# A change to a kernel

A Trainium2 kernel in Tile for eight cores. Each change is traced through the code before it is run; then its result is given, and at the end why.

## The inputs

From the reference program:

~~~python
kernel_name = 'mk_decoder_postln_d1_seqx_r8_68d850'
~~~

The reference program's inputs, by name, type and shape, before any split over the cores:

~~~text
x: bfloat16 [64, 64, 128]
ctx_768: bfloat16 [64, 64, 96]
L0_attn_g1: bfloat16 [128]
L0_attn_Wq: bfloat16 [1024, 128]
L0_attn_Wkv: bfloat16 [128, 128]
L0_attn_Wout: bfloat16 [128, 1024]
L0_attn_g2: bfloat16 [128]
L0_xattn_Wq: bfloat16 [128, 1024]
L0_xattn_Wk: bfloat16 [96, 1024]
L0_xattn_Wv: bfloat16 [96, 1024]
L0_xattn_Wo: bfloat16 [1024, 128]
L0_xattn_bo: bfloat16 [128]
L0_ffn_Wr: bfloat16 [8, 128]
L0_ffn_br: bfloat16 [8]
L0_ffn_Wl1: bfloat16 [8, 128, 512]
L0_ffn_bl1: bfloat16 [8, 512]
L0_ffn_Wl2: bfloat16 [8, 256, 128]
L0_ffn_bl2: bfloat16 [8, 128]
L0_ffn_biases_N: bfloat16 [8]
~~~

## The kernel

This version passes the check below. Parts that the changes do not touch are left out, as marked.

~~~python
import numpy as np
import ml_dtypes
from contextlib import ExitStack
from concourse import mybir, bass
from concourse.kernels.custom_comms.mesh import tile_mesh_allgather_device
BF = mybir.dt.bfloat16
FH = mybir.dt.float16
F32 = mybir.dt.float32
AF = mybir.ActivationFunctionType
OP = mybir.AluOpType
AX = mybir.AxisListType
ET = mybir.EngineType
ALL = ("core_a", "core_b", "hbm")
G = 4
HP = 8
MASK = -30000.0
SC2 = 2.0 ** 20
NBANK = 7
ACTX = (1, 3, 5)
RPRIO = 200
SPLITS = ((0, 256), (256, 256))
PE, ACT, DVE, POOL = "PE", "ACT", "DVE", "POOL"
C_ID, C_MQ, C_SE, C_PQ, C_SQ, CW = 0, 128, 192, 704, 960, 1984
def input_shard_spec():
    return {
        "x": (ALL, None, None),
        "ctx_768": (ALL, None, None),
        "L0_xattn_Wq": (None, ALL),
        "L0_xattn_Wk": (None, ALL),
        "L0_xattn_Wv": (None, ALL),
        "L0_xattn_Wo": (ALL, None),
    }
def _consts():
    c = np.zeros((128, CW), np.float32)
    p = np.arange(128)
    h2 = p // 64
    c[:, 0:128] = np.eye(128)
    i64 = p % 64
    c[:, C_MQ:C_MQ + 64] = np.where(np.arange(64)[None, :] > i64[:, None], MASK, 0.0)
    c[:, C_SE:C_SE + 512] = (p % 32)[:, None] == (np.arange(512) // 64)[None, :]
    for t in range(8):
        c[:, C_PQ + 32 * t:C_PQ + 32 * t + 32] = (np.arange(32)[None, :] % 16) == 2 * t + h2[:, None]
        c[:, C_SQ + 128 * t:C_SQ + 128 * t + 128] = SC2 ** 0.5 * ((p[:, None] % 16) == 2 * t + h2[None, :])
    return c.astype(np.float16)
def _consts_bf():
    c = np.zeros((128, 257), np.float32)
    p = np.arange(128)
    c[:, 0:128] = np.eye(128)
    c[:, 128:256] = (p[:, None] // 64) == (p[None, :] // 64)
    c[:, 256] = -1.0 * ((p % 32) >= 16)
    return c.astype(ml_dtypes.bfloat16)
class Bank:
    def __init__(self, name, dt=F32, cls=None):
        self.name, self.dt, self.cls, self.users, self.left, self.t = name, dt, cls, 0, 0, None
    def __getitem__(self, k):
        return self.t[k]
class Lazy:
    def __init__(self, mk):
        self.mk, self.t = mk, None
    def __getitem__(self, k):
        if self.t is None:
            self.t = self.mk()
        return self.t[k]
class Plan:
    HOP, SAME = 0.2, 0.12
    FILL = 0.8
    RES = 0.3
    QUOTA = dict(pm=4, bg=2, pq=3, ffn=5)
    def __init__(self):
        self.ops = []
        self.writers = {}
    def load(self, key, t):
        self.writers.setdefault(key, []).append(("t", t))
    def op(self, engs, fn, r=(), w=(), banks=(), prio=None, lat=0.0):
        if isinstance(engs, tuple):
            engs = [engs]
        deps, t0 = [], 0.0
        for k in r:
            assert k in self.writers, k
            for x in self.writers[k]:
                if isinstance(x, tuple):
                    t0 = max(t0, x[1])
                else:
                    deps.append(x)
        i = len(self.ops)
        for b in banks:
            b.users += 1
        self.ops.append(dict(engs=engs, fn=fn, deps=deps, t0=t0, banks=banks, prio=i if prio is None else prio, lat=lat,
                             name=w[0] if w else ""))
        for k in w:
            self.writers.setdefault(k, []).append(i)
        return i
    def chain(self, eng, steps, r=(), w=(), banks=(), prio=None):
        i = None
        for n, (cost, fn) in enumerate(steps):
            last = n == len(steps) - 1
            key = f"chain{len(self.ops)}"
            i = self.op((eng, cost), lambda e, fn=fn: fn(), r=r, w=w if last else [key], banks=banks, prio=prio)
            r = [key]
        return i
    def run(self, alloc, warm):
        ops = self.ops
        free = {PE: 0.0, ACT: 0.0, DVE: 0.0, POOL: 0.0}
        banks = [0.0] * NBANK
        for o in ops:
            for b in o["banks"]:
                b.left = b.users
        end, eng_of = {}, {}
        held = dict.fromkeys(self.QUOTA, 0)
        todo = set(range(len(ops)))
        order = []
        while todo:
            cand = []
            for i in todo:
                o = ops[i]
                if any(d not in end for d in o["deps"]):
                    continue
                new = [b for b in o["banks"] if b.left == b.users]
                if len(new) > len(banks) or any(b.cls and held[b.cls] >= self.QUOTA[b.cls] for b in new):
                    continue
                bt = sorted(banks)[len(new) - 1] + self.HOP if new else 0.0
                opts = []
                for e, c in o["engs"]:
                    s = max([free[e], o["t0"], bt] + [end[d] + ((0.0 if e == PE else self.SAME) if eng_of[d] == e else self.HOP) for d in o["deps"]])
                    opts.append((round(s + (c - o["engs"][0][1]), 2), e, c, s))
                k, e, c, s = min(opts)
                cand.append(((k, o["prio"], i), i, e, c, s, new))
            best = min(cand)[:] if cand else None
            if best is not None:
                _, i, e, c, s, new = best
                for x in sorted(cand, key=lambda x: x[0][1:]):
                    if x[2] == e and x[0][1] < best[0][1] and x[4] < s + self.RES * c:
                        best = x
                        break
            assert best is not None, "out of banks"
            _, i, e, c, s, new = best
            todo.remove(i)
            o = ops[i]
            o["start"], o["eng"], o["cost"] = s, e, c
            free[e] = s + c
            end[i] = s + c + o["lat"]
            eng_of[i] = e
            banks.sort()
            for b in new:
                banks.pop(0)
                if b.cls:
                    held[b.cls] += 1
            for b in o["banks"]:
                b.left -= 1
                if b.left == 0:
                    banks.append(end[i])
                    if b.cls:
                        held[b.cls] -= 1
            order.append((i, e, new, s))
        last = 1.0
        for i, e, new, s in order:
            if e == PE:
                warm(int((s - last) * (self.FILL if s < 20.0 else 0.0) / 0.27))
                last = s + dict(ops[i]["engs"])[PE]
            for b in new:
                b.t = alloc(b)
            ops[i]["fn"](e)
        return max(end.values())
def pe_t(*cols):
    return 0.04 + sum(max(c, 64) for c in cols) / 1900.0
def kernel(tc, ins, outs):
    nc = tc.nc
    out = outs[0]
    groups = [list(range(8))]
    V, S, T, P = nc.vector, nc.scalar, nc.tensor, nc.gpsimd
    ENG = {PE: T, ACT: S, DVE: V, POOL: P}
    with ExitStack() as es:
        es.enter_context(nc.allow_low_precision(reason="16-bit operands"))
        cp = es.enter_context(tc.sbuf_pool(name="const", bufs=1))
        pb = es.enter_context(tc.psum_pool(name="pbig", bufs=NBANK))
        wk = es.enter_context(tc.sbuf_pool(name="work", bufs=8))
        pw_ = es.enter_context(tc.psum_pool(name="pwarm", bufs=1))
        wtile = cp.tile([128, 512], BF, name="wtile")
        V.memset(wtile[:], 0.0)
        wbank = pw_.tile([128, 512], F32, name="wbank")
        def warm(k):
            for _ in range(k):
                T.matmul(wbank[:], lhsT=wtile[:, 0:128], rhs=wtile[:], start=True, stop=True)
        pl = Plan()
        def alloc(b):
            return pb.tile([128, 512 if b.dt == F32 else 1024], b.dt, tag="bank", name=b.name)
        def sb_(name, shape, dt):
            return cp.tile(shape, dt, name=name)
        S.preload_act_table_set("natural_log_exp_and_others")
        xs = sb_("xs", [128, G, 128], BF)
        for hf in range(2):
# ... lines 192 to 198 left out
        ch = sb_("ch", [128, CW], FH)
        ident = sb_("ident", [128, 128], FH)
        nc.scalar.dma_start(out=ident[:], in_=cht[:, 0:128])
        ident = ident[:]
# ... lines 203 to 212 left out
        P.dma_start(out=xq[:], in_=ins["L0_xattn_Wq"][:, :])
        xkv = sb_("xkv", [96, 2, 128], BF)
        P.dma_start(out=xkv[:, 0, :], in_=ins["L0_xattn_Wk"][:, :])
        P.dma_start(out=xkv[:, 1, :], in_=ins["L0_xattn_Wv"][:, :])
        xo = sb_("xo", [128, 128], BF)
        P.dma_start(out=xo[:], in_=ins["L0_xattn_Wo"][:, :])
        nc.sync.dma_start(out=ch[:, 128:C_SQ], in_=cht[:, 128:C_SQ])
        nc.sync.dma_start(out=ch[:, C_SQ:CW], in_=cht[:, C_SQ:CW])
        maskq = ch[:, C_MQ:C_MQ + 64]
        ctx = sb_("ctx", [128, G, 96], BF)
        nc.sync.dma_start(out=ctx[:], in_=ins["ctx_768"].rearrange("b s d -> (b s) d").rearrange("(g p) d -> p g d", p=128))
        wo = sb_("wo", [128, 1024], BF)
        nc.sync.dma_start(out=wo[:], in_=ins["L0_attn_Wout"][:, :])
        g2b = sb_("g2b", [128, 128], BF)
        nc.sync.dma_start(out=g2b[:], in_=ins["L0_attn_g2"].rearrange("(a d) -> a d", a=1).to_broadcast([128, 128]))
        bnb = sb_("bnb", [128, 8], BF)
        nc.sync.dma_start(out=bnb[:], in_=ins["L0_ffn_biases_N"].rearrange("(a d) -> a d", a=1).to_broadcast([128, 8]))
        bor = sb_("bor", [1, 136], BF)
        nc.sync.dma_start(out=bor[:, 0:128], in_=ins["L0_xattn_bo"].rearrange("(a d) -> a d", a=1))
        nc.sync.dma_start(out=bor[:, 128:136], in_=ins["L0_ffn_br"].rearrange("(a d) -> a d", a=1))
        bl2 = sb_("bl2", [8, 128], BF)
        nc.sync.dma_start(out=bl2[:], in_=ins["L0_ffn_bl2"][:, :])
        w1 = sb_("w1", [128, 8, 512], BF)
        w1b = sb_("w1b", [128, 8, 512], BF)
        w1a = sb_("w1a", [128, 8, 512], FH)
        w2 = sb_("w2", [128, 8, 2, 128], BF)
        for key, t in dict(xs0=2.4, xs1=3.0, cb=2.7, idh=2.9, rows=4.6, wkv=3.0, wq0=3.8, wq1=4.4, xw=5.4, ch=5.0, csq=5.8, ctx=6.5, wo=7.3, vec=9.0,
                           w1=18.0, w2=21.0).items():
            pl.load(key, t)
        ones1 = sb_("ones1", [1, 128], BF)
        epst = sb_("epst", [128, 1], F32)
        half = sb_("half", [128, 4], F32)
        kbd = sb_("kbd", [128, 8, 2, 64], FH)
        vbd = sb_("vbd", [128, 8, 2, 64], FH)
        mineAB = sb_("mineAB", [128, 4, 128], FH)
        nm32 = sb_("nm32", [128, 16, 32], FH)
        P.memset(ones1[:], 1.0)
# ... lines 250 to 252 left out
        P.memset(half[:], -0.5)
        P.memset(mineAB[:], 0.0)
        P.memset(kbd[:], 0.0)
        P.memset(vbd[:], 0.0)
        P.memset(nm32[:], 0.0)
        pl.load("zero", 2.0)
        uid = [0]
        def tmp(shape, dt, nm="t"):
            uid[0] += 1
            return sb_(f"{nm}{uid[0]}", shape, dt)
        def rot(shape, dt, tag, bufs):
            return Lazy(lambda: wk.tile(shape, dt, tag=tag, name=tag, bufs=bufs))
        def copy(e, dst, src):
            if e == ACT:
                S.copy(dst, src)
            else:
                ENG[e].tensor_copy(dst, src)
        def rstd_op(var_fn, n, r, w):
            rs = tmp([128, n], F32, "rs")
            lv = tmp([128, n], F32, "lv")
            s1 = {ACT: lambda: S.activation(lv[:], var_fn(), AF.Ln, bias=epst[:]),
                  POOL: lambda: P.tensor_scalar(lv[:], var_fn(), 1e-5, None, OP.add)}
            s2 = {ACT: lambda: S.activation(rs[:], lv[:], AF.Exp, scale=-0.5),
                  POOL: lambda: P.tensor_tensor(rs[:], lv[:], half[:, 0:n], OP.pow)}
            return rs, lambda e, prio=None: pl.chain(e, [(0.19 if e == ACT else 0.18, s1[e]), (0.1 if e == ACT else 0.35 + 0.16 * n, s2[e])],
                                                     r=r, w=w, prio=prio)
        tab = []
# ... lines 280 to 304 left out
            def f(e):
                for j, g in enumerate(gs):
                    T.transpose(bk[:, 128 * j:128 * j + 128], xn[:, g, :], ident)
# ... lines 308 to 310 left out
        def prep_rows():
            bk = Bank("pr", BF)
            def f(e, bk=bk):
                T.transpose(bk[:, 0:41], rows[:], identb[0:41, 0:41])
            pl.op((PE, pe_t(64)), f, r=["rows", "cb"], w=["prows"], banks=[bk])
            def f(e, bk=bk):
                V.tensor_copy(colsf[:, 0:41], bk[:, 0:41])
                V.tensor_copy(wrT[:], bk[:, 33:41])
            pl.op((DVE, 0.25), f, r=["prows"], w=["colsf"], banks=[bk])
        def prep_weights():
            bk1 = Bank("pw", BF)
            def f(e):
                T.transpose(bk1[:, 128:256], wkv[:], identb)
            pl.op((PE, pe_t(128)), f, r=["wkv", "cb"], w=["pwkv"], banks=[bk1])
            def f(e):
                V.tensor_copy(wkvT[:, 0:2, :], bk1[:, 128:192].unsqueeze(1).to_broadcast([128, 2, 64]))
                V.tensor_copy(wkvT[:, 2, :], bk1[:, 192:256])
# ... lines 328 to 330 left out
                def f(e, bk2=bk2, k=k):
                    for t in range(4):
                        T.transpose(bk2[:, 128 * t:128 * t + 128], wq[:, 4 * k + t, :], identb)
# ... lines 334 to 355 left out
            def f(e):
                for a in range(2):
                    P.tensor_copy(xnD[:, bs, a, :], xnT[:, 256 * hf:256 * hf + 256].rearrange("p (b j) -> p b j", b=4))
            pl.op((POOL, 0.6), f, r=[f"xnT{hf}"], w=[f"xnD{hf}"])
            bk = Bank("pv")
            def f(e):
                for b in range(4):
                    T.matmul(bk[:, 64 * b:64 * b + 64], lhsT=xnD[:, 4 * hf + b].rearrange("p a j -> p (a j)"), rhs=wkvT[:, 2, :], start=True, stop=True)
# ... lines 364 to 368 left out
        def prep_q(hf):
            hs = slice(256 * hf, 256 * hf + 256)
            q2s = []
            for u in range(4):
                bq = Bank("pq", cls="pq")
                q2 = rot([128, 2, 256], BF, "q2s", 5)
                def f(e, u=u, bq=bq):
                    for i in range(2):
                        T.matmul(bq[:, 256 * i:256 * i + 256], lhsT=wqT[:, 2 * u + i, :], rhs=xnT[:, hs], start=True, stop=True)
                pl.op((PE, pe_t(256, 256)), f, r=[f"wqT{u // 2}", f"xnT{hf}"], w=[f"pq{hf}{u}"], banks=[bq])
                qv = lambda u=u: q_sb[:, 2 * u:2 * u + 2, hs]
                pl.op([(ACT, 0.48), (DVE, 0.6)], lambda e, bq=bq, qv=qv: copy(e, qv(), bq[:].rearrange("p (t i) -> p t i", t=2)),
                      r=[f"pq{hf}{u}"], w=[f"q{hf}"], banks=[bq])
                pl.op([(DVE, 0.34), (POOL, 1.1)], lambda e, qv=qv, q2=q2: ENG[e].tensor_tensor(q2[:], qv(), qv(), OP.mult),
                      r=[f"q{hf}"], w=[f"qq{hf}"])
                q2s.append(q2)
            pnq = Bank("pnq")
            qn = sb_(f"qn{hf}", [128, 64], F32)
            rqh = sb_(f"rqh{hf}", [128, 64], BF)
            rq = sb_(f"rq{hf}", [128, 64], BF)
            def f(e):
                for t in range(HP):
                    for b in range(4):
                        T.matmul(pnq[32 * b:32 * b + 32, 0:64], lhsT=ch[:, C_PQ + 32 * t:C_PQ + 32 * t + 32],
                                 rhs=q2s[t // 2][:, t % 2, 64 * b:64 * b + 64], start=(t == 0), stop=(t == HP - 1), tile_position=(0, 32 * b))
            pl.op((PE, pe_t(512)), f, r=[f"qq{hf}", "ch"], w=[f"pnq{hf}"], banks=[pnq])
            pl.op((DVE, 0.13), lambda e: V.tensor_scalar(qn[:], pnq[:, 0:64], 1e-24, None, OP.max), r=[f"pnq{hf}"], w=[f"qm{hf}"], banks=[pnq])
            tab.append(pl.chain(ACT, [(0.14, lambda: S.activation(qn[:], qn[:], AF.Ln, scale=SC2)),
                                      (0.14, lambda: S.activation(qn[:], qn[:], AF.Exp, scale=-0.5))], r=[f"qm{hf}"], w=[f"qn{hf}"]))
            pl.chain(DVE, [(0.1, lambda: V.tensor_copy(rqh[:], qn[:])),
                           (0.2, lambda: V.scalar_tensor_tensor(rq[:], rqh[:], cneg[:], qn[:], OP.mult, OP.add))],
                     r=[f"qn{hf}", "cneg"], w=[f"rq{hf}"])
            pRs = [Bank("pRq") for b in range(4)]
            def f(e):
                for t in range(HP):
                    for b in range(4):
                        r = slice(32 * b, 32 * b + 32)
                        T.matmul(pRs[b][:, 64 * t:64 * t + 64], lhsT=ch[r, C_SQ + 128 * t:C_SQ + 128 * t + 128],
                                 rhs=rq[r, :], start=True, stop=True, tile_position=(32 * b, 0))
            pl.op((PE, pe_t(600)), f, r=[f"rq{hf}", "csq"], w=[f"pRq{hf}"], banks=pRs)
            for b in range(4):
                def f(e, b=b):
                    sl = (slice(None), slice(None), slice(256 * hf + 64 * b, 256 * hf + 64 * b + 64))
                    V.tensor_tensor(qh[sl], q_sb[sl], pRs[b][:].rearrange("p (t i) -> p t i", t=HP), OP.mult)
# ... lines 413 to 417 left out
        AB = sb_("AB", [128, 8, 512], FH)
        bk = Bank("pt", BF)
        def f(e, bk=bk):
            T.transpose(bk[:, 0:128], xq[:], identb)
            T.transpose(bk[:, 128:224], xkv[:, 0, :], identb[0:96, 0:96])
            T.transpose(bk[:, 256:352], xkv[:, 1, :], identb[0:96, 0:96])
        pl.op((PE, pe_t(128, 96, 96)), f, r=["xw", "cb"], w=["pt"], banks=[bk], prio=903)
        def f(e, bk=bk):
            copy(e, xT[:, 0, :], bk[:, 0:128])
            copy(e, xT[:, 1:3, 0:96], bk[:, 128:384].rearrange("p (a c) -> p a c", a=2)[:, :, 0:96])
        pl.op([(ACT, 0.45), (DVE, 0.35)], f, r=["pt"], w=["xT"], banks=[bk], prio=904)
        bks = [Bank("pab0"), Bank("pab1")]
        def f(e, bks=bks):
            for h in range(2):
                r = slice(64 * h, 64 * h + 64)
                T.matmul(bks[h][0:96, 0:128], lhsT=xT[r, 1, 0:96], rhs=xT[r, 0, :], start=True, stop=True)
                T.matmul(bks[h][0:96, 128:256], lhsT=xT[r, 2, 0:96], rhs=xo[r, :], start=True, stop=True)
        pl.op((PE, pe_t(512)), f, r=["xT", "xw"], w=["pab"], banks=bks, prio=905)
        def f(e, bks=bks):
            for h in range(2):
                V.tensor_scalar(mineAB[0:96, h, :], bks[h][0:96, 0:128], 0.125, None, OP.mult)
                V.tensor_copy(mineAB[0:96, 2 + h, :], bks[h][0:96, 128:256])
        pl.op((DVE, 0.85), f, r=["pab", "zero"], w=["mineAB"], banks=bks, prio=906)
        pl.op((POOL, 2.0), lambda e: tile_mesh_allgather_device(tc, AB[:], mineAB[:].rearrange("p a f -> p (a f)"), "R p f -> S p R f", replica_groups=groups),
              r=["mineAB"], w=["AB"], prio=907, lat=4.0)
        def f(e):
            P.memset(w1[:, 0, 0:1], 0.0)
            P.memset(w2[:, 0, 0, 0:1], 0.0)
            P.memset(w1b[96:128, :, :], 0.0)
            nc.sync.dma_start(out=w1[0:127, :, :], in_=ins["L0_ffn_Wl1"].rearrange("n d h -> d n h")[0:127])
            nc.sync.dma_start(out=w1[127:128, :, :], in_=ins["L0_ffn_bl1"].rearrange("(a n) h -> a n h", a=1))
            nc.sync.dma_start(out=w1b[0:127, :, :], in_=ins["L0_ffn_Wl1"].rearrange("n d h -> d n h")[127:128].to_broadcast([127, 8, 512]))
            nc.sync.dma_start(out=w2[:], in_=ins["L0_ffn_Wl2"].rearrange("n (c p) d -> p n c d", p=128))
        pl.op((POOL, 3.5), f, r=["mineAB"], prio=908)
        for x in range(8):
            pl.op((POOL, 1.0), lambda e, x=x: P.tensor_tensor(w1a[:, x, :], w1[:, x, :], w1b[:, x, :], OP.subtract), r=["w1"], w=[f"w1a{x}"],
                  prio=1600 + x)
        woT = sb_("woT", [128, HP, 128], BF)
        for k in range(2):
            bk = Bank("pwo", BF)
            def f(e, bk=bk, k=k):
                for t in range(4):
                    T.transpose(bk[:, 128 * t:128 * t + 128], wo[:, 512 * k + 128 * t:512 * k + 128 * t + 128], identb)
            pl.op((PE, pe_t(512)), f, r=["wo", "cb"], w=[f"pwo{k}"], banks=[bk], prio=1500)
            pl.op([(DVE, 0.35), (ACT, 0.5)], lambda e, bk=bk, k=k: copy(e, woT[:, 4 * k:4 * k + 4, :].rearrange("p t f -> p (t f)"), bk[:, 0:512]),
                  r=[f"pwo{k}"], w=["woT"], banks=[bk], prio=1500)
        ctxT = sb_("ctxT", [96, 512], BF)
        bk = Bank("pc", BF)
        def f(e, bk=bk):
            for g in range(G):
                T.transpose(bk[0:96, 128 * g:128 * g + 128], ctx[:, g, :], identb)
        pl.op((PE, pe_t(512)), f, r=["ctx", "cb"], w=["pc"], banks=[bk], prio=1400)
        pl.op([(DVE, 0.35), (ACT, 0.5)], lambda e, bk=bk: copy(e, ctxT[:], bk[0:96, 0:512]), r=["pc"], w=["ctxT"], banks=[bk], prio=1400)
        def softmax(nm, i, pm, front_r, front, front_c):
            u32 = tmp([128, 32], FH, "u")
            ex = rot([128, 512], FH, "ex", 6)
            pn = rot([128, 512], FH, "pn", 6)
            pT = rot([128, 512], FH, "pT", 6)
            s8 = tmp([128, 8], F32, "s8")
            r8 = tmp([128, 8], F32, "r8")
            pl.op((PE, front_c), front, r=front_r, w=[f"pm{nm}"], banks=[pm])
            pl.chain(DVE, [
                (0.6, lambda: V.tensor_reduce(nm32[:, i, 0:8], pm[:].rearrange("p (h j) -> p h j", h=8), AX.X, OP.max, negate=True)),
                (0.1, lambda: V.transpose(u32[:], nm32[:, i, :]))], r=[f"pm{nm}", "zero"], w=[f"u{nm}"], banks=[pm])
            def f(e):
                for g in range(4):
                    r = slice(32 * g, 32 * g + 32)
                    T.matmul(pm[r, :], lhsT=u32[r, :], rhs=ch[r, C_SE:C_SE + 512], start=False, stop=True, tile_position=(32 * g, 32 * g),
                             skip_group_check=True)
            pl.op((PE, pe_t(600)), f, r=[f"u{nm}", "ch"], w=[f"pn{nm}"], banks=[pm])
            tab.append(pl.op((ACT, 0.48), lambda e: S.activation(ex[:], pm[:], AF.Exp), r=[f"pn{nm}"], w=[f"ex{nm}"], banks=[pm]))
            hs = rot([128, 8, 32], F32, "hs", 4)
            ex2 = lambda: ex[:].rearrange("p (h a j) -> p h a j", h=8, a=2)
            pl.op((POOL, 0.52), lambda e: P.tensor_tensor(hs[:], ex2()[:, :, 0, :], ex2()[:, :, 1, :], OP.add), r=[f"ex{nm}"], w=[f"hs{nm}"])
            pl.chain(DVE, [(0.34, lambda: V.tensor_reduce(s8[:], hs[:], AX.X, OP.add)),
                           (0.12, lambda: V.reciprocal(r8[:], s8[:]))], r=[f"hs{nm}"], w=[f"r8{nm}"])
            def f(e):
                ENG[e].tensor_tensor(pn[:].rearrange("p (h j) -> p h j", h=8), ex[:].rearrange("p (h j) -> p h j", h=8),
                                     r8[:].unsqueeze(2).to_broadcast([128, 8, 64]), OP.mult)
            pl.op((POOL, 1.05), f, r=[f"r8{nm}", f"ex{nm}"], w=[f"pr{nm}"])
            bt = Bank("ptr", FH)
            def f(e):
                for t in range(4):
                    T.transpose(bt[:, 128 * t:128 * t + 128], pn[:, 128 * t:128 * t + 128], ident)
            pl.op((PE, pe_t(512)), f, r=[f"pr{nm}", "ch"], w=[f"ptr{nm}"], banks=[bt])
            pl.op([(DVE, 0.34), (ACT, 0.48)], lambda e: copy(e, pT[:], bt[:, 0:512]), r=[f"ptr{nm}"], w=[f"pT{nm}"], banks=[bt])
            return pT
        oT = [[None, None] for _ in range(G)]
        def self_unit(g, k):
            nm = f"s{g}{k}"
            pm = Bank("pm", cls="pm")
            def front(e):
                T.matmul(pm[:], lhsT=ident, rhs=maskq.unsqueeze(1).to_broadcast([128, 8, 64]), start=True, stop=False, skip_group_check=True)
                for t in range(4):
                    for b2 in range(2):
                        T.matmul(pm[64 * b2:64 * b2 + 64, 128 * t:128 * t + 128],
                                 lhsT=qh[:, 4 * k + t, 128 * g + 64 * b2:128 * g + 64 * b2 + 64],
                                 rhs=kbd[:, 2 * g + b2].rearrange("p h j -> p (h j)"), start=False, stop=True, skip_group_check=True)
            pT = softmax(nm, 2 * g + k, pm, [f"qh{g}", f"kbd{g // 2}", "ch"], front, pe_t(1024))
            po = Bank("po")
            def f(e):
                for b2 in range(2):
                    T.matmul(po[:].rearrange("p (t i) -> p t i", t=4)[:, :, 64 * b2:64 * b2 + 64],
                             lhsT=vbd[:, 2 * g + b2].rearrange("p h j -> p (h j)"),
                             rhs=pT[:].rearrange("p (t i) -> p t i", t=4)[:, :, 64 * b2:64 * b2 + 64], start=True, stop=True,
                             skip_group_check=True)
            pl.op((PE, pe_t(512)), f, r=[f"pT{nm}", f"vbd{g // 2}"], w=[f"po{nm}"], banks=[po])
            o_ = tmp([128, 512], FH, "oT")
            pl.op([(ACT, 0.48), (DVE, 0.6)], lambda e: copy(e, o_[:], po[:]), r=[f"po{nm}"], w=[f"o{g}{k}"], banks=[po])
            oT[g][k] = o_
        x1, x1T, x2 = [None] * G, [None] * G, [None] * G
        x2Ta = sb_("x2Ta", [128, 512], FH)
        x2To = sb_("x2To", [128, 512], FH)
        P.memset(x2To[96:128, :], 1.0)
        def stats(src):
            st = tmp([128, 6], F32, "st")
            mv = tmp([128, 2], F32, "mv")
            return mv, [(0.2, lambda: V.bn_stats(st[:], src())), (0.08, lambda: V.bn_aggr(mv[:], st[:]))]
        def ln_out(g, t2, key, nm, dstT, r2):
            mv, sf = r2
            rs, f = rstd_op(lambda: mv[:, 1:2], 1, [key], [f"rs{nm}{g}"])
            if nm == "x2":
                f(POOL)
# ... lines 541 to 554 left out
            def f(e):
                for t in range(HP):
                    T.matmul(py[:, 0:128], lhsT=oT[g][t // 4][:, 128 * (t % 4):128 * (t % 4) + 128], rhs=woT[:, t, :],
                             start=(t == 0), stop=(t == HP - 1))
# ... lines 559 to 572 left out
        Z = sb_("Z", [128, HP, 8, 2, 64], FH)
        VW = sb_("VW", [128, 8, HP, 128], FH)
        def z_prep(t, prio):
            for h in range(2):
                bz = Bank("pz", cls="bg")
                pl.op((PE, pe_t(512)), lambda e, bz=bz, h=h: T.matmul(bz[:], lhsT=AB[0:96, t, 128 * h:128 * h + 128], rhs=ctxT[:], start=True, stop=True),
                      r=["AB", "ctxT"], w=[f"pz{t}{h}"], banks=[bz], prio=prio)
                pl.op((ACT, 0.48), lambda e, bz=bz, h=h: copy(e, Z[:, t, :, h, :], bz[:].rearrange("p (b j) -> p b j", b=8)),
                      r=[f"pz{t}{h}"], w=[f"Z{t // 4}"], banks=[bz], prio=prio)
        def vw_prep(b, prio):
            for k in range(2):
                bz = Bank("pvw", cls="bg")
                def f(e, k=k, bz=bz):
                    for h in range(2):
                        T.matmul(bz[64 * h:64 * h + 64, :], lhsT=ctxT[:, 64 * b:64 * b + 64],
                                 rhs=AB[0:96, 4 * k:4 * k + 4, 256 + 128 * h:384 + 128 * h], start=True, stop=True)
                pl.op((PE, pe_t(512)), f, r=["AB", "ctxT"], w=[f"pvw{b}{k}"], banks=[bz], prio=prio)
                pl.op((ACT, 0.48), lambda e, bz=bz, k=k: copy(e, VW[:, b, 4 * k:4 * k + 4, :], bz[:].rearrange("p (t o) -> p t o", t=4)),
                      r=[f"pvw{b}{k}"], w=[f"VW{b // 2}"], banks=[bz], prio=prio)
        pN = [[None, None] for _ in range(G)]
        def cross_unit(g, k):
            nm = f"c{g}{k}"
            pm = Bank("pm", cls="pm")
            def front(e):
                for b2 in range(2):
                    T.matmul(pm[64 * b2:64 * b2 + 64, :], lhsT=x1T[g][:, 64 * b2:64 * b2 + 64],
                             rhs=Z[:, 4 * k:4 * k + 4, 2 * g + b2].rearrange("p t h j -> p t (h j)"), start=True, stop=True)
            pN[g][k] = softmax(nm, 8 + 2 * g + k, pm, [f"x1T{g}", f"Z{k}"], front, pe_t(512))
        def cross_out(g):
            py = Bank("py")
            def f(e):
                T.matmul(py[:, 0:128], lhsT=ones1[:], rhs=bor[:, 0:128], start=True, stop=False, skip_group_check=True)
                for t in range(HP):
                    for b2 in range(2):
                        T.matmul(py[64 * b2:64 * b2 + 64, 0:128],
                                 lhsT=pN[g][t // 4][:, 128 * (t % 4) + 64 * b2:128 * (t % 4) + 64 * b2 + 64],
                                 rhs=VW[:, 2 * g + b2, t, :], start=False, stop=(t == HP - 1), skip_group_check=True)
            pl.op((PE, pe_t(1024)), f, r=[f"pTc{g}0", f"pTc{g}1", f"VW{g}", "vec", "zero"], w=[f"pyc{g}"], banks=[py])
            t2 = tmp([128, 128], F32, "t2")
            r2 = stats(lambda: t2[:])
            pl.chain(DVE, [(0.2, lambda: V.tensor_tensor(t2[:], py[:, 0:128], x1[g][:], OP.add))] + r2[1],
                     r=[f"pyc{g}", f"x1{g}"], w=[f"t2c{g}"], banks=[py])
            x2[g] = ln_out(g, t2, f"t2c{g}", "x2", x2Ta[:, 128 * g:128 * g + 128], r2)
        for t in range(HP):
# ... lines 617 to 619 left out
        def self_group(g):
            for k in range(2):
                self_unit(g, k)
            self_out(g)
        def cross_group(g):
            for k in range(2):
                cross_unit(g, k)
            cross_out(g)
# ... lines 628 to 634 left out
        for si, (lo, n) in enumerate(SPLITS):
# ... lines 636 to 638 left out
            def f(e, bs=bs, gs=gs):
                for j, g in enumerate(gs):
                    T.matmul(bs[:, 8 * j:8 * j + 8], lhsT=x2Ta[:, 128 * g:128 * g + 128], rhs=wrT[:], start=True, stop=False, skip_group_check=True)
                    T.matmul(bs[:, 8 * j:8 * j + 8], lhsT=ones1[:], rhs=bor[:, 128:136], start=False, stop=True, skip_group_check=True)
# ... lines 643 to 661 left out
            def f(e, be=be, ew=ew, m=m):
                for j in range(m):
                    T.transpose(be[0:8, 128 * j:128 * j + 128], ew[:, j, :], ident)
# ... lines 665 to 669 left out
            for x0 in range(0, 8, per):
                bE = Bank("pE", FH)
                def f(e, bE=bE, x0=x0, per=per, ew=ew, m=m, n=n):
                    for i in range(per):
                        for j in range(m):
                            T.transpose(bE[:, n * i + 128 * j:n * i + 128 * j + 128], ew[:, j, x0 + i:x0 + i + 1].to_broadcast([128, 128]), ident)
                pl.op((PE, pe_t(per * n)), f, r=[f"ew{si}"], w=[f"pE{si}{x0}"], banks=[bE], prio=RPRIO)
                pl.op((DVE, 0.08 + per * n / 1920), lambda e, bE=bE, x0=x0, per=per, n=n, lo=lo, x2w=x2wA: V.tensor_tensor(
                    x2w[:, x0:x0 + per, lo:lo + n], x2To[:, lo:lo + n].unsqueeze(1).to_broadcast([128, per, n]),
                    bE[:, 0:per * n].rearrange("p (a b) -> p a b", a=per), OP.mult),
                    r=[f"pE{si}{x0}"] + [f"x2o{g}" for g in gs], w=[f"x2w{si}{x}" for x in range(x0, x0 + per)], banks=[bE], prio=RPRIO)
            for x in range(8):
                ba, bb = Bank("pa", cls="ffn"), Bank("pb", cls="ffn")
                sa = rot([128, 2, n], BF, "sa", 6)
                ge = rot([128, 2, n], BF, "ge", 6)
                def f(e, x=x, ba=ba, lo=lo, n=n):
                    for c in range(2):
                        T.matmul(ba[:, n * c:n * c + n], lhsT=w1a[:, x, 128 * c:128 * c + 128], rhs=x2To[:, lo:lo + n], start=True, stop=True, skip_group_check=True)
                pl.op((PE, pe_t(n, n)), f, r=[f"x2o{g}" for g in gs] + [f"w1a{x}"], w=[f"ha{si}{x}"], banks=[ba])
                pl.op((ACT, 0.06 + 2 * n / 1200), lambda e, ba=ba, sa=sa, n=n: S.activation(sa[:].rearrange("p c n -> p (c n)"), ba[:, 0:2 * n], AF.Silu),
                      r=[f"ha{si}{x}", "silu"], w=[f"sa{si}{x}"], banks=[ba])
                def f(e, x=x, bb=bb, lo=lo, n=n, x2w=x2wA):
                    for c in range(2):
                        T.matmul(bb[:, n * c:n * c + n], lhsT=w1a[:, x, 256 + 128 * c:384 + 128 * c], rhs=x2w[:, x, lo:lo + n], start=True, stop=True, skip_group_check=True)
                pl.op((PE, pe_t(n, n)), f, r=[f"x2w{si}{x}", f"w1a{x}"], w=[f"hb{si}{x}"], banks=[bb])
                if x in ACTX:
                    tb = rot([128, 2, n], BF, "tb", 4)
                    pl.op((ACT, 0.06 + 2 * n / 1200), lambda e, bb=bb, tb=tb, n=n: S.copy(tb[:].rearrange("p c n -> p (c n)"), bb[:, 0:2 * n]),
                          r=[f"hb{si}{x}"], w=[f"tb{si}{x}"], banks=[bb])
                    pl.op([(DVE, 0.07 + n / 960), (POOL, 0.1 + n / 260)], lambda e, tb=tb, sa=sa, ge=ge: ENG[e].tensor_tensor(ge[:], tb[:], sa[:], OP.mult),
                          r=[f"tb{si}{x}", f"sa{si}{x}"], w=[f"ge{si}{x}"])
                else:
                    pl.op((DVE, 0.07 + 2 * n / 960), lambda e, bb=bb, sa=sa, ge=ge, n=n: V.tensor_tensor(
                        ge[:].rearrange("p c n -> p (c n)"), bb[:, 0:2 * n], sa[:].rearrange("p c n -> p (c n)"), OP.mult),
                        r=[f"hb{si}{x}", f"sa{si}{x}"], w=[f"ge{si}{x}"], banks=[bb])
                gts.append(ge)
            py = Bank("pyf")
            def f(e, py=py, m=m, lo=lo, n=n, ewT=ewT):
                T.matmul(py[:, 0:n], lhsT=ones1[:], rhs=zrow[:, 0:n], start=True, stop=False, skip_group_check=True)
                for j in range(m):
                    T.matmul(py[:, 128 * j:128 * j + 128], lhsT=ewT[:, j:n:m], rhs=bl2[:], start=False, stop=False, skip_group_check=True)
                    T.matmul(py[:, 128 * j:128 * j + 128], lhsT=x2Ta[:, lo + j:lo + n:m], rhs=ident, start=False, stop=False, skip_group_check=True)
            pl.op((PE, pe_t(2 * n)), f, r=[f"ewT{si}"] + [f"x2T{g}" for g in gs] + ["vec"], w=[f"pyf{si}"], banks=[py])
            prev = f"pyf{si}"
            for x in range(8):
                def f(e, py=py, x=x, m=m, n=n, ge=gts[x]):
                    for j in range(m):
                        for c in range(2):
                            T.matmul(py[:, 128 * j:128 * j + 128], lhsT=ge[:, c, j:n:m], rhs=w2[:, x, c, :], start=False,
                                     stop=(x == 7 and c == 1), skip_group_check=True)
                pl.op((PE, pe_t(2 * n)), f, r=[f"ge{si}{x}", "w2", prev], w=[f"pyf{si}{x}"], banks=[py])
                prev = f"pyf{si}{x}"
            mine = tmp([128, m, 128], BF, "mine")
            mv = tmp([128, m, 2], F32, "mvf")
            for j in range(m):
                st = tmp([128, 6], F32, "st")
                pl.chain(DVE, [(0.2, lambda st=st, py=py, j=j: V.bn_stats(st[:], py[:, 128 * j:128 * j + 128])),
                               (0.08, lambda st=st, mv=mv, j=j: V.bn_aggr(mv[:, j, :], st[:]))], r=[prev], w=[f"mvf{si}"], banks=[py])
            rs, f = rstd_op(lambda mv=mv: mv[:, :, 1], m, [f"mvf{si}"], [f"rsf{si}"])
            f(POOL)
            for j in range(m):
                pl.op((DVE, 0.32), lambda e, j=j, py=py, mv=mv, rs=rs, mine=mine: V.tensor_scalar(
                    mine[:, j, :], py[:, 128 * j:128 * j + 128], mv[:, j, 0:1], rs[:, j:j + 1], OP.subtract, OP.mult),
                    r=[f"rsf{si}"], w=[f"mine{si}"], banks=[py])
            ev = sb_(f"every{si}", [128, 8, n], BF)
            def f(e, si=si, ev=ev, mine=mine, lo=lo, n=n, m=m):
                tile_mesh_allgather_device(tc, ev[:], mine[:].rearrange("p g f -> p (g f)"), "R p f -> S p R f", replica_groups=groups)
                of = out.rearrange("b s d -> (b s) d").rearrange("(r k) d -> r k d", r=8)[:, lo:lo + n, :].rearrange("r (p m) d -> p r m d", m=m)
                nc.sync.dma_start(out=of, in_=ev[:].rearrange("p r (m d) -> p r m d", m=m))
            pl.op((POOL, 2.0), f, r=[f"mine{si}"], w=[f"out{si}"])
        with tc.manual_schedule(engines={ET.PE, ET.Activation, ET.DVE, ET.Pool}):
            span = pl.run(alloc, warm)
        print("planned span", span)
~~~

## The check

Each version is built for the chip and then run in the instruction-level simulator with its race detector on. The run must end, and the outputs must be finite and agree with the reference within bounds. A version can fail by a data race, a semaphore race, a deadlock, NaN or inf, wrong values, a read of memory that it has not written, or a refusal by the build. The simulator fills memory that was never written with NaN and refuses most reads of bytes that still belong to an earlier tile. Tile gives a tile its slot at its first write; tiles of one tag take their slots in the order in which the code first writes them, while other ready work may be reordered; a deadlock over slots is found when the kernel is built.

## Change 1, to the kernel above

~~~diff
--- before.py
+++ after.py
@@ -19,7 +19,7 @@
 ACTX = (1, 3, 5)
 RPRIO = 200
 SPLITS = ((0, 256), (256, 256))
-PE, ACT, DVE, POOL = "PE", "ACT", "DVE", "POOL"
+PE, ACT, DVE, POOL, SPQ = "PE", "ACT", "DVE", "POOL", "SPQ"
 C_ID, C_MQ, C_SE, C_PQ, C_SQ, CW = 0, 128, 192, 704, 960, 1984
 def input_shard_spec():
     return {
@@ -50,13 +50,15 @@
     c[:, 256] = -1.0 * ((p % 32) >= 16)
     return c.astype(ml_dtypes.bfloat16)
 class Bank:
+    psum = True
     def __init__(self, name, dt=F32, cls=None):
         self.name, self.dt, self.cls, self.users, self.left, self.t = name, dt, cls, 0, 0, None
     def __getitem__(self, k):
         return self.t[k]
 class Lazy:
-    def __init__(self, mk):
-        self.mk, self.t = mk, None
+    psum = False
+    def __init__(self, mk, cls):
+        self.mk, self.t, self.cls, self.users, self.left = mk, None, cls, 0, 0
     def __getitem__(self, k):
         if self.t is None:
             self.t = self.mk()
@@ -65,7 +67,7 @@
     HOP, SAME = 0.2, 0.12
     FILL = 0.8
     RES = 0.3
-    QUOTA = dict(pm=4, bg=2, pq=3, ffn=5)
+    QUOTA = dict(pm=4, bg=2, pq=3, ffn=5, ex=6, pn=6, pT=6, hs=4, q2s=5, sa=6, ge=6, tb=4)
     def __init__(self):
         self.ops = []
         self.writers = {}
@@ -100,7 +102,7 @@
         return i
     def run(self, alloc, warm):
         ops = self.ops
-        free = {PE: 0.0, ACT: 0.0, DVE: 0.0, POOL: 0.0}
+        free = {PE: 0.0, ACT: 0.0, DVE: 0.0, POOL: 0.0, SPQ: 8.0}
         banks = [0.0] * NBANK
         for o in ops:
             for b in o["banks"]:
@@ -116,9 +118,10 @@
                 if any(d not in end for d in o["deps"]):
                     continue
                 new = [b for b in o["banks"] if b.left == b.users]
-                if len(new) > len(banks) or any(b.cls and held[b.cls] >= self.QUOTA[b.cls] for b in new):
+                np_ = sum(b.psum for b in new)
+                if np_ > len(banks) or any(b.cls and held[b.cls] >= self.QUOTA[b.cls] for b in new):
                     continue
-                bt = sorted(banks)[len(new) - 1] + self.HOP if new else 0.0
+                bt = sorted(banks)[np_ - 1] + self.HOP if np_ else 0.0
                 opts = []
                 for e, c in o["engs"]:
                     s = max([free[e], o["t0"], bt] + [end[d] + ((0.0 if e == PE else self.SAME) if eng_of[d] == e else self.HOP) for d in o["deps"]])
@@ -142,13 +145,15 @@
             eng_of[i] = e
             banks.sort()
             for b in new:
-                banks.pop(0)
+                if b.psum:
+                    banks.pop(0)
                 if b.cls:
                     held[b.cls] += 1
             for b in o["banks"]:
                 b.left -= 1
                 if b.left == 0:
-                    banks.append(end[i])
+                    if b.psum:
+                        banks.append(end[i])
                     if b.cls:
                         held[b.cls] -= 1
             order.append((i, e, new, s))
@@ -158,7 +163,8 @@
                 warm(int((s - last) * (self.FILL if s < 20.0 else 0.0) / 0.27))
                 last = s + dict(ops[i]["engs"])[PE]
             for b in new:
-                b.t = alloc(b)
+                if b.psum:
+                    b.t = alloc(b)
             ops[i]["fn"](e)
         return max(end.values())
 def pe_t(*cols):
@@ -232,12 +238,13 @@
         nc.sync.dma_start(out=bor[:, 128:136], in_=ins["L0_ffn_br"].rearrange("(a d) -> a d", a=1))
         bl2 = sb_("bl2", [8, 128], BF)
         nc.sync.dma_start(out=bl2[:], in_=ins["L0_ffn_bl2"][:, :])
+        zt = nc.inline_tensor(np.zeros((1, 4096), ml_dtypes.bfloat16), name="zt")
         w1 = sb_("w1", [128, 8, 512], BF)
         w1b = sb_("w1b", [128, 8, 512], BF)
         w1a = sb_("w1a", [128, 8, 512], FH)
         w2 = sb_("w2", [128, 8, 2, 128], BF)
         for key, t in dict(xs0=2.4, xs1=3.0, cb=2.7, idh=2.9, rows=4.6, wkv=3.0, wq0=3.8, wq1=4.4, xw=5.4, ch=5.0, csq=5.8, ctx=6.5, wo=7.3, vec=9.0,
-                           w1=18.0, w2=21.0).items():
+                           w1=26.0, w2=29.0).items():
             pl.load(key, t)
         ones1 = sb_("ones1", [1, 128], BF)
         epst = sb_("epst", [128, 1], F32)
@@ -261,7 +268,7 @@
             uid[0] += 1
             return sb_(f"{nm}{uid[0]}", shape, dt)
         def rot(shape, dt, tag, bufs):
-            return Lazy(lambda: wk.tile(shape, dt, tag=tag, name=tag, bufs=bufs))
+            return Lazy(lambda: wk.tile(shape, dt, tag=tag, name=tag, bufs=bufs), tag if tag in pl.QUOTA else None)
         def copy(e, dst, src):
             if e == ACT:
                 S.copy(dst, src)
@@ -380,7 +387,7 @@
                 pl.op([(ACT, 0.48), (DVE, 0.6)], lambda e, bq=bq, qv=qv: copy(e, qv(), bq[:].rearrange("p (t i) -> p t i", t=2)),
                       r=[f"pq{hf}{u}"], w=[f"q{hf}"], banks=[bq])
                 pl.op([(DVE, 0.34), (POOL, 1.1)], lambda e, qv=qv, q2=q2: ENG[e].tensor_tensor(q2[:], qv(), qv(), OP.mult),
-                      r=[f"q{hf}"], w=[f"qq{hf}"])
+                      r=[f"q{hf}"], w=[f"qq{hf}"], banks=[q2])
                 q2s.append(q2)
             pnq = Bank("pnq")
             qn = sb_(f"qn{hf}", [128, 64], F32)
@@ -391,7 +398,7 @@
                     for b in range(4):
                         T.matmul(pnq[32 * b:32 * b + 32, 0:64], lhsT=ch[:, C_PQ + 32 * t:C_PQ + 32 * t + 32],
                                  rhs=q2s[t // 2][:, t % 2, 64 * b:64 * b + 64], start=(t == 0), stop=(t == HP - 1), tile_position=(0, 32 * b))
-            pl.op((PE, pe_t(512)), f, r=[f"qq{hf}", "ch"], w=[f"pnq{hf}"], banks=[pnq])
+            pl.op((PE, pe_t(512)), f, r=[f"qq{hf}", "ch"], w=[f"pnq{hf}"], banks=[pnq] + q2s)
             pl.op((DVE, 0.13), lambda e: V.tensor_scalar(qn[:], pnq[:, 0:64], 1e-24, None, OP.max), r=[f"pnq{hf}"], w=[f"qm{hf}"], banks=[pnq])
             tab.append(pl.chain(ACT, [(0.14, lambda: S.activation(qn[:], qn[:], AF.Ln, scale=SC2)),
                                       (0.14, lambda: S.activation(qn[:], qn[:], AF.Exp, scale=-0.5))], r=[f"qm{hf}"], w=[f"qn{hf}"]))
@@ -443,12 +450,13 @@
         def f(e):
             P.memset(w1[:, 0, 0:1], 0.0)
             P.memset(w2[:, 0, 0, 0:1], 0.0)
-            P.memset(w1b[96:128, :, :], 0.0)
+            P.memset(w1b[:, 0, 0:1], 0.0)
+            nc.sync.dma_start(out=w1b[127:128, :, :], in_=zt[:, :].rearrange("a (n h) -> a n h", n=8))
             nc.sync.dma_start(out=w1[0:127, :, :], in_=ins["L0_ffn_Wl1"].rearrange("n d h -> d n h")[0:127])
             nc.sync.dma_start(out=w1[127:128, :, :], in_=ins["L0_ffn_bl1"].rearrange("(a n) h -> a n h", a=1))
             nc.sync.dma_start(out=w1b[0:127, :, :], in_=ins["L0_ffn_Wl1"].rearrange("n d h -> d n h")[127:128].to_broadcast([127, 8, 512]))
             nc.sync.dma_start(out=w2[:], in_=ins["L0_ffn_Wl2"].rearrange("n (c p) d -> p n c d", p=128))
-        pl.op((POOL, 3.5), f, r=["mineAB"], prio=908)
+        pl.op((POOL, 0.1), f, r=["mineAB"], prio=908)
         for x in range(8):
             pl.op((POOL, 1.0), lambda e, x=x: P.tensor_tensor(w1a[:, x, :], w1[:, x, :], w1b[:, x, :], OP.subtract), r=["w1"], w=[f"w1a{x}"],
                   prio=1600 + x)
@@ -485,22 +493,18 @@
                     T.matmul(pm[r, :], lhsT=u32[r, :], rhs=ch[r, C_SE:C_SE + 512], start=False, stop=True, tile_position=(32 * g, 32 * g),
                              skip_group_check=True)
             pl.op((PE, pe_t(600)), f, r=[f"u{nm}", "ch"], w=[f"pn{nm}"], banks=[pm])
-            tab.append(pl.op((ACT, 0.48), lambda e: S.activation(ex[:], pm[:], AF.Exp), r=[f"pn{nm}"], w=[f"ex{nm}"], banks=[pm]))
+            tab.append(pl.op((ACT, 0.48), lambda e: S.activation(ex[:], pm[:], AF.Exp), r=[f"pn{nm}"], w=[f"ex{nm}"], banks=[pm, ex]))
             hs = rot([128, 8, 32], F32, "hs", 4)
             ex2 = lambda: ex[:].rearrange("p (h a j) -> p h a j", h=8, a=2)
-            pl.op((POOL, 0.52), lambda e: P.tensor_tensor(hs[:], ex2()[:, :, 0, :], ex2()[:, :, 1, :], OP.add), r=[f"ex{nm}"], w=[f"hs{nm}"])
+            pl.op((POOL, 0.52), lambda e: P.tensor_tensor(hs[:], ex2()[:, :, 0, :], ex2()[:, :, 1, :], OP.add), r=[f"ex{nm}"], w=[f"hs{nm}"], banks=[ex, hs])
             pl.chain(DVE, [(0.34, lambda: V.tensor_reduce(s8[:], hs[:], AX.X, OP.add)),
-                           (0.12, lambda: V.reciprocal(r8[:], s8[:]))], r=[f"hs{nm}"], w=[f"r8{nm}"])
+                           (0.12, lambda: V.reciprocal(r8[:], s8[:]))], r=[f"hs{nm}"], w=[f"r8{nm}"], banks=[hs])
             def f(e):
                 ENG[e].tensor_tensor(pn[:].rearrange("p (h j) -> p h j", h=8), ex[:].rearrange("p (h j) -> p h j", h=8),
                                      r8[:].unsqueeze(2).to_broadcast([128, 8, 64]), OP.mult)
-            pl.op((POOL, 1.05), f, r=[f"r8{nm}", f"ex{nm}"], w=[f"pr{nm}"])
-            bt = Bank("ptr", FH)
-            def f(e):
-                for t in range(4):
-                    T.transpose(bt[:, 128 * t:128 * t + 128], pn[:, 128 * t:128 * t + 128], ident)
-            pl.op((PE, pe_t(512)), f, r=[f"pr{nm}", "ch"], w=[f"ptr{nm}"], banks=[bt])
-            pl.op([(DVE, 0.34), (ACT, 0.48)], lambda e: copy(e, pT[:], bt[:, 0:512]), r=[f"ptr{nm}"], w=[f"pT{nm}"], banks=[bt])
+            pl.op((POOL, 1.05), f, r=[f"r8{nm}", f"ex{nm}"], w=[f"pr{nm}"], banks=[ex, pn])
+            pl.op((SPQ, 0.45), lambda e: nc.sync.dma_start_transpose(out=pT[:].rearrange("p (t i) -> p t i", t=4), in_=pn[:]),
+                  r=[f"pr{nm}", "AB"], w=[f"pT{nm}"], lat=2.1, banks=[pn, pT])
             return pT
         oT = [[None, None] for _ in range(G)]
         def self_unit(g, k):
@@ -521,7 +525,7 @@
                              lhsT=vbd[:, 2 * g + b2].rearrange("p h j -> p (h j)"),
                              rhs=pT[:].rearrange("p (t i) -> p t i", t=4)[:, :, 64 * b2:64 * b2 + 64], start=True, stop=True,
                              skip_group_check=True)
-            pl.op((PE, pe_t(512)), f, r=[f"pT{nm}", f"vbd{g // 2}"], w=[f"po{nm}"], banks=[po])
+            pl.op((PE, pe_t(512)), f, r=[f"pT{nm}", f"vbd{g // 2}"], w=[f"po{nm}"], banks=[po, pT])
             o_ = tmp([128, 512], FH, "oT")
             pl.op([(ACT, 0.48), (DVE, 0.6)], lambda e: copy(e, o_[:], po[:]), r=[f"po{nm}"], w=[f"o{g}{k}"], banks=[po])
             oT[g][k] = o_
@@ -607,7 +611,7 @@
                         T.matmul(py[64 * b2:64 * b2 + 64, 0:128],
                                  lhsT=pN[g][t // 4][:, 128 * (t % 4) + 64 * b2:128 * (t % 4) + 64 * b2 + 64],
                                  rhs=VW[:, 2 * g + b2, t, :], start=False, stop=(t == HP - 1), skip_group_check=True)
-            pl.op((PE, pe_t(1024)), f, r=[f"pTc{g}0", f"pTc{g}1", f"VW{g}", "vec", "zero"], w=[f"pyc{g}"], banks=[py])
+            pl.op((PE, pe_t(1024)), f, r=[f"pTc{g}0", f"pTc{g}1", f"VW{g}", "vec", "zero"], w=[f"pyc{g}"], banks=[py] + pN[g])
             t2 = tmp([128, 128], F32, "t2")
             r2 = stats(lambda: t2[:])
             pl.chain(DVE, [(0.2, lambda: V.tensor_tensor(t2[:], py[:, 0:128], x1[g][:], OP.add))] + r2[1],
@@ -687,7 +691,7 @@
                         T.matmul(ba[:, n * c:n * c + n], lhsT=w1a[:, x, 128 * c:128 * c + 128], rhs=x2To[:, lo:lo + n], start=True, stop=True, skip_group_check=True)
                 pl.op((PE, pe_t(n, n)), f, r=[f"x2o{g}" for g in gs] + [f"w1a{x}"], w=[f"ha{si}{x}"], banks=[ba])
                 pl.op((ACT, 0.06 + 2 * n / 1200), lambda e, ba=ba, sa=sa, n=n: S.activation(sa[:].rearrange("p c n -> p (c n)"), ba[:, 0:2 * n], AF.Silu),
-                      r=[f"ha{si}{x}", "silu"], w=[f"sa{si}{x}"], banks=[ba])
+                      r=[f"ha{si}{x}", "silu"], w=[f"sa{si}{x}"], banks=[ba, sa])
                 def f(e, x=x, bb=bb, lo=lo, n=n, x2w=x2wA):
                     for c in range(2):
                         T.matmul(bb[:, n * c:n * c + n], lhsT=w1a[:, x, 256 + 128 * c:384 + 128 * c], rhs=x2w[:, x, lo:lo + n], start=True, stop=True, skip_group_check=True)
@@ -695,13 +699,13 @@
                 if x in ACTX:
                     tb = rot([128, 2, n], BF, "tb", 4)
                     pl.op((ACT, 0.06 + 2 * n / 1200), lambda e, bb=bb, tb=tb, n=n: S.copy(tb[:].rearrange("p c n -> p (c n)"), bb[:, 0:2 * n]),
-                          r=[f"hb{si}{x}"], w=[f"tb{si}{x}"], banks=[bb])
+                          r=[f"hb{si}{x}"], w=[f"tb{si}{x}"], banks=[bb, tb])
                     pl.op([(DVE, 0.07 + n / 960), (POOL, 0.1 + n / 260)], lambda e, tb=tb, sa=sa, ge=ge: ENG[e].tensor_tensor(ge[:], tb[:], sa[:], OP.mult),
-                          r=[f"tb{si}{x}", f"sa{si}{x}"], w=[f"ge{si}{x}"])
+                          r=[f"tb{si}{x}", f"sa{si}{x}"], w=[f"ge{si}{x}"], banks=[tb, sa, ge])
                 else:
                     pl.op((DVE, 0.07 + 2 * n / 960), lambda e, bb=bb, sa=sa, ge=ge, n=n: V.tensor_tensor(
                         ge[:].rearrange("p c n -> p (c n)"), bb[:, 0:2 * n], sa[:].rearrange("p c n -> p (c n)"), OP.mult),
-                        r=[f"hb{si}{x}", f"sa{si}{x}"], w=[f"ge{si}{x}"], banks=[bb])
+                        r=[f"hb{si}{x}", f"sa{si}{x}"], w=[f"ge{si}{x}"], banks=[bb, sa, ge])
                 gts.append(ge)
             py = Bank("pyf")
             def f(e, py=py, m=m, lo=lo, n=n, ewT=ewT):
@@ -717,7 +721,7 @@
                         for c in range(2):
                             T.matmul(py[:, 128 * j:128 * j + 128], lhsT=ge[:, c, j:n:m], rhs=w2[:, x, c, :], start=False,
                                      stop=(x == 7 and c == 1), skip_group_check=True)
-                pl.op((PE, pe_t(2 * n)), f, r=[f"ge{si}{x}", "w2", prev], w=[f"pyf{si}{x}"], banks=[py])
+                pl.op((PE, pe_t(2 * n)), f, r=[f"ge{si}{x}", "w2", prev], w=[f"pyf{si}{x}"], banks=[py, gts[x]])
                 prev = f"pyf{si}{x}"
             mine = tmp([128, m, 128], BF, "mine")
             mv = tmp([128, m, 2], F32, "mvf")
@@ -737,6 +741,6 @@
                 of = out.rearrange("b s d -> (b s) d").rearrange("(r k) d -> r k d", r=8)[:, lo:lo + n, :].rearrange("r (p m) d -> p r m d", m=m)
                 nc.sync.dma_start(out=of, in_=ev[:].rearrange("p r (m d) -> p r m d", m=m))
             pl.op((POOL, 2.0), f, r=[f"mine{si}"], w=[f"out{si}"])
-        with tc.manual_schedule(engines={ET.PE, ET.Activation, ET.DVE, ET.Pool}):
+        with tc.manual_schedule(engines={ET.PE, ET.Activation, ET.DVE, ET.Pool, ET.SP}):
             span = pl.run(alloc, warm)
         print("planned span", span)
~~~

### Trace

1. The hunks, in order.
 - New name `SPQ`. `Bank.psum = True`; `Lazy.psum = False`, and `Lazy` takes `cls` and gains `users` and `left`.
 - `QUOTA` gains the work tags ex, pn, pT, hs, q2s, sa, ge, tb.
 - `run` counts only PSUM entries against `banks` and calls `alloc` only for those; `free` gains `SPQ: 8.0`.
 - DRAM constant `zt` of 4096 bf16 zeros; planned times of w1 and w2 become 26 and 29.
 - `rot` passes the tag as class.
 - The q2, ex, hs, pn, pT, sa, tb and ge tiles are listed in `banks` of their users.
 - `w1b`: the memset over partitions 96 to 127 becomes one element per partition plus a DMA of zeros to partition 127.
 - The four PE transposes through bank `ptr` and the copy to `pT` become one `nc.sync.dma_start_transpose`.
 - `manual_schedule` adds `ET.SP`.

2. Planner arithmetic. Is the free-bank list handled correctly when a step starts only `Lazy` tiles? Then `np_ = 0`, `bt = 0.0`, and no `pop` happens. For Exp, `banks=[pm, ex]`: pm is already live, ex is new with psum False. For ge in the other branch, `[bb, sa, ge]`: only ge is new. Releases append to `banks` only under `if b.psum`. Seven entries remain conserved. `b.t = alloc(b)` is skipped for `Lazy`, whose `__getitem__` makes its own tile at first use. The tuples in `cand` differ at `i`, so `new` is never compared.

3. Does every use of a counted tile appear? ex: Exp, the hs add, the pn multiply, so users = 3. hs: the add and two chain steps, 3. pn: multiply and transpose, 2. pT: transpose, then `po` (self) or `pyc` through `[py] + pN[g]`. q2: the multiply and `pnq`. sa: Silu and the ge multiply. tb: copy and multiply. ge: multiply and `pyf{si}{x}`. The lists `q2s`, `pN[g]` and `gts` must be full when read: `q2s` has four entries after its loop, `gts` eight, and `cross_group` calls both `cross_unit`s before `cross_out`. The quotas 6, 6, 6, 4, 5, 6, 6, 4 equal the `bufs` values given to `rot`.

4. Can the quotas leave the planner with nothing ready, raising "out of banks"?
 - q2s has five slots and `pnq0` needs four. hf 0's u = 2, 3 need `wqT1`, so hf 1's u = 0, 1 could come between. The passing code had five real slots too: a sixth first write ahead of `pnq` would need the first five to hold one whole half. Nothing in the diff alters planned costs before `mineAB`, and the quota acts only at the sixth tile, so an order that built before does not strand here.
 - pT: six held tiles out of the eight cross tiles contain at least two full pairs, each released by its `pyc`; a self tile is released by its own `po`. No stuck state is visible, given banks.
 - ffn: five `ba` banks with six sa tiles held and no `hb` run would be stuck. That needs eleven `ha` ahead of every `hb`, but split 0 has eight, so split 1 would have to run well ahead. `w1a` now starts at 26 at the earliest and comes one per Pool slot, which paces `ha` and `hb` alike.
 - ge: `pyf` goes in x order; a stall could come from a low odd x delayed behind six later ge tiles. Selection by earliest start makes that unlikely, though the lines do not exclude it. This stays a residual risk.

5. Does putting SP in manual order make a cycle? SP receives its work in emission order: the w1b, w1 and w2 loads, sixteen transposes and two output stores, plus whatever the gather itself places there. Transpose 1 waits for pn, emitted earlier on Pool. Transpose 7 needs a pT slot; the quota lets it be emitted only after the last reader of some pT. The same holds for pn, whose last reader is now on SP. Each printed wait points backwards in emission order, so no cycle forms as long as the slot is taken from those released.

6. Is the transposed layout the same? Before: `bt[p, 128t+i] = pn[i, 128t+p]`, then a copy of 512 columns. Now the output is `pT` viewed `p t i` with t = 4, i = 128, and the input is [128, 512]. The natural reading of a transposed [128, 512] split into four blocks is `out[p, t, i] = in[i, 128t+p]`, the same map. Both are fp16; the Trainium skill's DMA page asks for a 2-byte dtype, a partition count that is a multiple of 16, an SBUF destination and an issue from SP or ACT. All four hold: 128 partitions, rows of 1024 bytes, issued on sync. That page does not say how a 3-D destination is taken.

7. Transposes in flight together: the DMA page says transposes from two descriptor streams corrupt each other. All sixteen come from SP, one stream; no printed line issues one from ACT or GpSimd.

8. Transposes beside remote writes: the skill's hang page describes a hard hang when crossbar transposes and remote writes overlap in a cycle. The first gather: every transpose has "AB" in `r`, so it is emitted after it, and Tile serializes transposes against collectives and remote sends. The output gathers: FFN Silu reads "silu", while `tab` collects all Exp steps, presumably for that key; its line is omitted. Sixteen transposes each at 0.45 plus 2.1 come well before eight experts finish. A faster core's write arriving at a slower core depends on the gather's handshake, which is not printed. It remains the riskiest overlap on hardware.

9. `w1b` partition 127. Who writes it before the subtraction? `zt[:, :]` becomes [1, 8, 512], matching `w1b[127:128, :, :]`, 8192 bytes of bf16 zeros. Partitions 0 to 126 get the broadcast load. Together 128 partitions × 4096 elements are covered. The one-element memset overlaps both DMAs and is ordered as an earlier write. Row 127 of `w1a` stays bias minus zero. The op is emitted soon after `mineAB`, while `w1a` carries t0 = 26, so the reads follow the writes in code order and Tile's dependencies do the waiting; 26 and 29 are planning figures only.

10. Space and legality: `zt` is in DRAM, no SBUF tile is added, and PSUM loses the `ptr` bank users. `ENG` has no SPQ entry, but the SPQ lambda ignores its argument. The warm-up branch is for PE only.

11. Weighing: the bookkeeping, tile coverage and emission order close on printed lines. The riskiest new access is the SP transpose from pn to pT; `banks=[pn, pT]` with `r=[f"pr{nm}", "AB"]` closes its slots and order. What remains is the planner's assertion, the builder's view of the 3-D transpose, and remote traffic beside transposes. The forecast is a pass.

Verdict before the run: it passes the check (chance of passing: 70 in 100).

### Result

The version passed the check.

## Why change 1 passed

A near version deadlocked:

~~~text
concourse.bass_interp.DeadlockException: Deadlock detected!
Tile sa_1486 (needed by I-1487, InstActivation from kernel.py::687) is waiting for a slot of tag 'sa' (without tag= or offset=, a tile's tag is its name) of pool 'work' (bufs=6); all of that tag's slots are held by sa_1425, sa_1434, sa_1448, sa_1454, sa_1470, sa_1482.
Tile pb_1545 (needed by I-1546, InstMatmult from kernel.py::691) is waiting for a slot of tag 'bank' of pool 'pbig' (bufs=7); all of that tag's slots are held by pa_1445, pb_1511, pb_1515, pb_1521, pb_1527, pb_1533, pb_1538.
If the tiles on a line above must be live at the same time, raise bufs= for their tag or give some of them another tag.
[cut]
~~~

From that version to this one (the hunks that bear on the fault; 9 others are left out):

~~~diff
--- before.py
+++ after.py
@@ -56,6 +57,7 @@
         return self.t[k]
 class Lazy:
-    def __init__(self, mk):
-        self.mk, self.t = mk, None
+    psum = False
+    def __init__(self, mk, cls):
+        self.mk, self.t, self.cls, self.users, self.left = mk, None, cls, 0, 0
     def __getitem__(self, k):
         if self.t is None:
@@ -66,5 +68,5 @@
     FILL = 0.8
     RES = 0.3
-    QUOTA = dict(pm=4, bg=2, pq=3, ffn=5)
+    QUOTA = dict(pm=4, bg=2, pq=3, ffn=5, ex=6, pn=6, pT=6, hs=4, q2s=5, sa=6, ge=6, tb=4)
     def __init__(self):
         self.ops = []
@@ -117,7 +119,8 @@
                     continue
                 new = [b for b in o["banks"] if b.left == b.users]
-                if len(new) > len(banks) or any(b.cls and held[b.cls] >= self.QUOTA[b.cls] for b in new):
+                np_ = sum(b.psum for b in new)
+                if np_ > len(banks) or any(b.cls and held[b.cls] >= self.QUOTA[b.cls] for b in new):
                     continue
-                bt = sorted(banks)[len(new) - 1] + self.HOP if new else 0.0
+                bt = sorted(banks)[np_ - 1] + self.HOP if np_ else 0.0
                 opts = []
                 for e, c in o["engs"]:
@@ -149,5 +153,6 @@
                 b.left -= 1
                 if b.left == 0:
-                    banks.append(end[i])
+                    if b.psum:
+                        banks.append(end[i])
                     if b.cls:
                         held[b.cls] -= 1
@@ -263,5 +269,5 @@
             return sb_(f"{nm}{uid[0]}", shape, dt)
         def rot(shape, dt, tag, bufs):
-            return Lazy(lambda: wk.tile(shape, dt, tag=tag, name=tag, bufs=bufs))
+            return Lazy(lambda: wk.tile(shape, dt, tag=tag, name=tag, bufs=bufs), tag if tag in pl.QUOTA else None)
         def copy(e, dst, src):
             if e == ACT:
@@ -686,5 +692,5 @@
                 pl.op((PE, pe_t(n, n)), f, r=[f"x2o{g}" for g in gs] + [f"w1a{x}"], w=[f"ha{si}{x}"], banks=[ba])
                 pl.op((ACT, 0.06 + 2 * n / 1200), lambda e, ba=ba, sa=sa, n=n: S.activation(sa[:].rearrange("p c n -> p (c n)"), ba[:, 0:2 * n], AF.Silu),
-                      r=[f"ha{si}{x}", "silu"], w=[f"sa{si}{x}"], banks=[ba])
+                      r=[f"ha{si}{x}", "silu"], w=[f"sa{si}{x}"], banks=[ba, sa])
                 def f(e, x=x, bb=bb, lo=lo, n=n, x2w=x2wA):
                     for c in range(2):
@@ -694,11 +700,11 @@
                     tb = rot([128, 2, n], BF, "tb", 4)
                     pl.op((ACT, 0.06 + 2 * n / 1200), lambda e, bb=bb, tb=tb, n=n: S.copy(tb[:].rearrange("p c n -> p (c n)"), bb[:, 0:2 * n]),
-                          r=[f"hb{si}{x}"], w=[f"tb{si}{x}"], banks=[bb])
+                          r=[f"hb{si}{x}"], w=[f"tb{si}{x}"], banks=[bb, tb])
                     pl.op([(DVE, 0.07 + n / 960), (POOL, 0.1 + n / 260)], lambda e, tb=tb, sa=sa, ge=ge: ENG[e].tensor_tensor(ge[:], tb[:], sa[:], OP.mult),
-                          r=[f"tb{si}{x}", f"sa{si}{x}"], w=[f"ge{si}{x}"])
+                          r=[f"tb{si}{x}", f"sa{si}{x}"], w=[f"ge{si}{x}"], banks=[tb, sa, ge])
                 else:
                     pl.op((DVE, 0.07 + 2 * n / 960), lambda e, bb=bb, sa=sa, ge=ge, n=n: V.tensor_tensor(
                         ge[:].rearrange("p c n -> p (c n)"), bb[:, 0:2 * n], sa[:].rearrange("p c n -> p (c n)"), OP.mult),
-                        r=[f"hb{si}{x}", f"sa{si}{x}"], w=[f"ge{si}{x}"], banks=[bb])
+                        r=[f"hb{si}{x}", f"sa{si}{x}"], w=[f"ge{si}{x}"], banks=[bb, sa, ge])
                 gts.append(ge)
             py = Bank("pyf")
~~~

The place most likely to break was the slot supply of the rotating work tiles once the order on PE, Activation, DVE, Pool and SP is fixed by `pl.run`. The near version already had the SP transpose, but its planner counted only PSUM banks: `rot` made a `Lazy` with no class and `QUOTA` stopped at `ffn=5`.

Its message shows the result. Tile `sa_1486`, needed by an `InstActivation`, waits while six `sa` tiles hold all of `bufs=6`; `pb_1545`, needed by an `InstMatmult`, waits while one `pa` and six `pb` tiles hold all seven banks. Likely the plan put a seventh Silu ahead of the multiplies that free `sa`, and those stood behind work needing the blocked engines; the middle of the chain is not printed.

This version refuses such an order: `held[b.cls] >= self.QUOTA[b.cls]` skips the Silu step while six `sa` are live, since it now carries `banks=[ba, sa]`. The release comes at the ge multiply, `banks=[bb, sa, ge]` or `banks=[tb, sa, ge]`, already emitted. The quotas equal the `bufs` given to `rot`. The rule, from the message and the code: with a fixed order, the last use of the slot that a tile takes must not wait on that tile's first write, or on work behind that write.

The trace in hindsight. Steps 3 and 5 decide it: every user of a counted tile is listed, and the quota makes slot waits point backwards in emission order. Recounted: 6, 6, 6, 4, 5, 6, 6, 4 match `bufs`.

Step 4 is false at "needs eleven `ha` ahead of every `hb`": the planner strands when the six live `sa` lack their own `hb`, while the `hb` of earlier experts may already have run; and where `bb` tiles of experts whose Silu has not run hold some of the five ffn banks, fewer than eleven `ha` suffice. The near version's six `sa` beside six `pb` are no instance of this, since its planner had no `sa` quota. The same step's "ffn: five `ba` banks" is only one possible mix, since `bb` shares that class.

The pass settles the "out of banks" doubt and the builder's view of the 3-D transpose. Step 8 guessed at the "silu" line and the gather's handshake; transposes beside remote writes on a chip stay not run.

To carry over. When a planner fixes the engine order, check that each rotating tag is counted against its `bufs`, with the tile listed at its first write and every later reader, unless the data dependencies alone already make its slot waits point backwards in emission order.
